# A change to a kernel

A Trainium2 kernel in raw Bass. Each change is traced through the code before it is run; then its result is given, and at the end why.

## The inputs

From the reference program:

~~~python
kernel_name = 'mk_xattn_seq_d2_seqx_r8_e5b3ff'
~~~

The reference program's inputs, by name, type and shape:

~~~text
x: float32 [8, 56, 256]
ctx_2048: float32 [8, 1500, 256]
mask_BxS2_bf1: bool [8, 1500]
L0_xattn_ln1_scale: float32 [256]
L0_xattn_ln1_offset: float32 [256]
L0_xattn_wq1: float32 [256, 2048]
L0_xattn_bq1: float32 [2048]
L0_xattn_wk1: float32 [256, 2048]
L0_xattn_bk1: float32 [2048]
L0_xattn_wv1: float32 [256, 2048]
L0_xattn_bv1: float32 [2048]
L0_xattn_wo1: float32 [2048, 256]
L0_xattn_bo1: float32 [256]
L0_xattn_bias_k1: float32 [1, 1, 16, 128]
L0_xattn_bias_v1: float32 [1, 1, 16, 128]
L0_xattn_ln2_scale: float32 [256]
L0_xattn_ln2_offset: float32 [256]
L0_xattn_wq2: float32 [256, 2048]
L0_xattn_bq2: float32 [2048]
L0_xattn_wk2: float32 [256, 2048]
L0_xattn_bk2: float32 [2048]
L0_xattn_wv2: float32 [256, 2048]
L0_xattn_bv2: float32 [2048]
L0_xattn_wo2: float32 [2048, 256]
L0_xattn_bo2: float32 [256]
L0_xattn_bias_k2: float32 [1, 1, 16, 128]
L0_xattn_bias_v2: float32 [1, 1, 16, 128]
L0_xattn_ln_mlp_scale: float32 [256]
L0_xattn_ln_mlp_offset: float32 [256]
L0_xattn_w_fc1: float32 [256, 1024]
L0_xattn_b_fc1: float32 [1024]
L0_xattn_w_fc2: float32 [1024, 256]
L0_xattn_b_fc2: float32 [256]
L1_xattn_Wq: float32 [256, 256]
L1_xattn_Wk: float32 [256, 256]
L1_xattn_Wv: float32 [256, 256]
L1_xattn_Wo: float32 [256, 256]
L1_xattn_ln_gamma: float32 [256]
L1_xattn_ln_beta: float32 [256]
L1_xattn_gate: float32 [1]
~~~

## The kernel

This version passes the check below. Parts that the changes do not touch are left out, as marked.

~~~python
from contextlib import ExitStack
import concourse.bass as bass
from concourse import mybir
ALU = mybir.AluOpType
ACT = mybir.ActivationFunctionType
F32 = mybir.dt.float32
F16 = mybir.dt.float16
BF16 = mybir.dt.bfloat16
U8 = mybir.dt.uint8
AX_X = mybir.AxisListType.X
B, Q, D, T, H, F = 8, 56, 256, 1500, 16, 1024
P = 128
DC = D // P
NQ = B * Q
R = H * Q
RT = R // P
NT = -(-T // P)
TC = NT * P
LAST = T - (NT - 1) * P
TILES = B * RT
QP = NQ // 4
NB = 3
CW = T // NB
TPB = NT // NB
# ... lines 25 to 30 left out
NW = H // HW
# ... lines 32 to 72 left out
def build(nc, x_t, ctx_nat, ctx_t, ctx_p, mask, pack, vrows, gate, wq, wk, wv, wo, wkv2, wq2, wo2, w1, w2, scratch, out):
    es = ExitStack()
    with es:
        def sb(name, shape, dt=F32):
            return es.enter_context(nc.sbuf_tensor(name, shape, dt))
        def sem(name):
            return es.enter_context(nc.semaphore(name))
        qc = sb("qc", [P, B, DC * R])
        qs16 = qc[:, :, :].bitcast(F16).rearrange("p b (s c r) -> p b s c r", s=2, c=DC)
        ctxT = sb("ctxT", [P, 2, 2, DC, TC], F16)
# ... lines 83 to 90 left out
        at = 2 * NT * UNIT // 2
# ... lines 92 to 116 left out
        probT = arena.bitcast(F16).rearrange("p (x r) -> p x r", x=2 * NT)
        prob = sb("prob", [P, 2, T + 4])
        WSL = DC * HPC * P
        at = 4 * WSL
# ... lines 121 to 123 left out
        at = 4 * WSL
        ph = arena[:, at:at + 2 * TC].bitcast(F16).rearrange("p (i n) -> p i n", i=2)
        at += 2 * TC
        pT = arena[:, at:at + 2 * TC].bitcast(F16).rearrange("p (i j r) -> p i j r", i=2, j=2 * NT)
        at += 2 * TC
# ... lines 129 to 150 left out
        ident16 = dmean[:, 0:P // 2].bitcast(F16)
# ... lines 152 to 163 left out
        at = 2 * NW * STEP
# ... lines 165 to 168 left out
        aph = flat[:, at:at + 2 * TC].bitcast(F16).rearrange("p (i n) -> p i n", i=2)
        ctxA = ctxT[:, 0, :, :, :].rearrange("p s c t -> p (s c t)").rearrange("p (s k c t) -> p s k c t", s=2, k=PIECES, c=DC)
        spare = ctxT[:, 1, :, :, :].rearrange("p s c t -> p (s c t)")
        wkv = spare[:, 0:2 * DC * UNIT].rearrange("p (s c e) -> p s c e", s=2, c=DC)
        wqa = spare[:, 2 * DC * UNIT:4 * DC * UNIT].bitcast(F32).rearrange("p (c w e) -> p c w e", c=DC, w=NW)
        woa = spare[:, 4 * DC * UNIT:6 * DC * UNIT].bitcast(F32).rearrange("p (w e) -> p w e", w=NW)
        kvraw = core[:, 0:DC * UNIT].rearrange("p (c e) -> p c e", c=DC)
        kvg = core[:, DC * UNIT:2 * DC * UNIT].rearrange("p (c e) -> p c e", c=DC)
        attnT = small[:, 0:NW * NQ].rearrange("p (w n) -> p w n", w=NW)
        hm = sb("hm", [P, HW])
        vbias = sb("vbias", [P, NW])
        SC = es.enter_context(nc.psum_tensor("SC", [P, 6 * 512], F32))
        S = [SC[:, i * 512:(i + 1) * 512] for i in range(NB)]
        TB = [SC[:, i * 512:(i + 1) * 512] for i in (3, 4)]
        M = SC[:, 5 * 512:6 * 512]
        PV = [es.enter_context(nc.psum_tensor(f"PV{i}", [P, 512], F32)) for i in range(2)]
        rs = S[0][:, 8:8 + NQ]
        VAR = [S[0], TB[0]]
        in_x = sem("in_x")
        mean_const = sem("mean_const")
        wo_half = sem("wo_half")
        var_half = sem("var_half")
        var_sum = sem("var_sum")
        f2_half = sem("f2_half")
        in_gate = sem("in_gate")
        in_kv = sem("in_kv")
        kv_scaled = sem("kv_scaled")
        wv2_ready = sem("wv2_ready")
        kv_mean = sem("kv_mean")
        kv_centred = sem("kv_centred")
        kv_hi = sem("kv_hi")
        kv_lo = sem("kv_lo")
# ... lines 201 to 206 stand in the diff
        as_score = sem("as_score")
        as_max = sem("as_max")
        as_exp = sem("as_exp")
        as_inv = sem("as_inv")
        as_scale = sem("as_scale")
        aph_hi = sem("aph_hi")
        aph_lo = sem("aph_lo")
        apth_full = [sem(f"apth_full{k}") for k in range(2)]
        aptl_full = [sem(f"aptl_full{k}") for k in range(2)]
        apv_done = sem("apv_done")
        attn_ready = sem("attn_ready")
        vb_mm = sem("vb_mm")
        vb_ready = sem("vb_ready")
        aw_mm = sem("aw_mm")
        ew_mm = sem("ew_mm")
        y_ready = sem("y_ready")
        in_pack = sem("in_pack")
        w_full = [sem(f"w_full{k}") for k in range(4)]
        stage_full = [sem(f"stage_full{k}") for k in range(4)]
        stage_free = sem("stage_free")
        mask_full = sem("mask_full")
        mask_ready = sem("mask_ready")
        const_ready = sem("const_ready")
        bkd_ready = sem("bkd_ready")
        bvd_ready = sem("bvd_ready")
        bvm_ready = sem("bvm_ready")
        mean_ready = sem("mean_ready")
        xc_ready = sem("xc_ready")
        sq_ready = sem("sq_ready")
        var_ready = sem("var_ready")
# ... lines 237 to 258 left out
        aq_lo = sem("aq_lo")
# ... lines 260 to 308 left out
        f1_lo = sem("f1_lo")
        h_hi = sem("h_hi")
        x_biased = sem("x_biased")
        bd_step = sem("bd_step")
        bq_scaled = sem("bq_scaled")
        def slot_uses(l, b, natural):
            return 2 * B * l + 2 * b + (2 if natural else 1) if l < 2 else 4 * B + b + 1
        chunks = []
        W_Q, W_O = [], []
        for l in range(2):
            W_Q.append(len(chunks))
            for n in range(2 * WCH):
                chunks.append(((wq, wk)[n % 2][l][n // 2], ((q_mm, H * l + HPC * (n // 2 + 1)),
                                                               (qp_mm, DC * (H * l + HPC * (n // 2 + 1))))[n % 2]))
            W_O.append(len(chunks))
            for n in range(2 * WCH):
                chunks.append(((wv, wo)[n % 2][l][n // 2], ((ah_mm, H * l + HPC * (n // 2) + 1),
                                                               (wo_mm, H * l + HPC * (n // 2 + 1)))[n % 2]))
        W_M = len(chunks)
        chunks += [((w1, w2)[n % 2][n // 2], ((f1_mm, f2_mm)[n % 2], 4 * (n // 2 + 1))) for n in range(4)]
        def split_of(i):
            n = i // 2
            w = chunks[n][0].shape[1] // 2
            part = slice(i % 2 * w, (i % 2 + 1) * w)
            to = [w16[:, n % 4, s, part] for s in range(2)]
            return [wring[:, n % 4, part]] + to
        HEAD_KV = {1: 0, 2: 1, 3: 2, 4: 3, 5: 4}
        LN_UNITS = [[0, 1, 2], [3, 4], [5, 6, 7]]
        FIRST_MLP_UNIT = 8
        MLP_UNITS = [9, 10, 11, 12, 13, 14, 15]
# ... lines 339 to 345 stand in the diff
        def slot_units(y):
            b, s = divmod(y, RT)
            return [NT * (b + 1) + j for j in SLOT_UNITS[s] if 0 <= y and NT * (b + 1) + j < NT * B]
        def turned_unit(y):
            b, s = divmod(y, RT)
            return NT * (b + 1) + SLOT_TURN[s] if s in SLOT_TURN and b + 1 < B else None
        def turns_through(n):
            b, j = divmod(n, NT)
            return TURNS * (b - 1) + 1 + list(SLOT_TURN.values()).index(j)
        def kt_count(b, k):
            return 16 * sum(1 for c in range(b + 1) if by_transfer(PIECES * c + k))
        def by_tensor(n):
            return n >= NT and n % NT in SLOT_TURN.values()
        def by_transfer(g):
            return [n for n in range(JP * g, JP * (g + 1)) if not by_tensor(n)]
        def query_bank(w):
            return (PV + TB[0:1] + PV[0:1])[w]
        def at_slot(table, y):
            b, s = divmod(y, RT)
            if s not in table:
                return None
            back, w = table[s]
            return (b + back, w) if 0 <= b + back < B else None
        def unit_bank(n, y):
            if n < FIRST_MLP_UNIT:
                return (M, S[1], PV[0][:, :], PV[1][:, :])[n % 4]
            if n < PRE_UNITS:
                return (M, S[1])[n % 2]
            return ([M] + TB)[(n - PRE_UNITS) % NB]
        def key_slot(n):
            return (VSLOTS + n % KSLOTS) * UNIT
        def unit_out(n, half):
            v, k = n % VSLOTS * UNIT, (VSLOTS + n % KSLOTS) * UNIT
            both = core16[:, v:v + 2 * (k - v)].rearrange("p (i n) -> p i n", i=2)[:, :, 0:UNIT]
# ... lines 380 to 385 stand in the diff
            v = n % VSLOTS * UNIT
            return core16[:, v + w * P:v + (w + 1) * P]
        def scores_of(y):
            return SC[:, 0:T]
        def col(name, c):
            a = PACK[name] + c
            return pk[:, a:a + 1]
        SETS = ((S[0], S[1], S[2]), (TB[0], TB[1], M))
        def head_bank(h):
            return (S[0], S[1], S[2], TB[1], M)[h % (HEADS_AHEAD + 1)]
        def key_bank(h, c):
            return PV[c] if h % 2 or h == H - 2 else S[c]
        def width(c):
            return LAST if c == NT - 1 else P
        block = es.enter_context(nc.Block())
        @block.sync
        def _(sp):
            def weights(lo, hi):
                for n in range(lo, hi):
                    if n >= 4:
                        sp.wait_ge(w_lo, 2 * (n - 3))
                    src = chunks[n][0]
                    sp.dma_start(wring[:, n % 4, 0:src.shape[1]], src).then_inc(w_full[n % 4], 16)
            def piece(l, b, k, natural):
                if l < 2:
                    n = 8 * (B * l + b) + (4 if natural else 0) + k
                    if n >= 4:
                        sp.wait_ge(stage_free, n - 3)
                    if B * l + b > B and not natural:
                        sp.wait_ge(stats_done, 4 * (b - 1) + k + 1)
# ... lines 416 to 442 left out
            def turn_high(t):
# ... lines 444 to 447 left out
                sp.dma_start_transpose(pT[:, i, 0:NT, :], ph[:, i, 0:TC]).then_inc(pth_full[i], 16)
            def turn_low(t):
                i = t % 2
                sp.wait_ge(ph_lo, t + 1)
                sp.dma_start_transpose(pT[:, i, NT:2 * NT, :], ph[:, i, TC:2 * TC]).then_inc(ptl_full[i], 16)
            def turn_average(t):
                g, s = divmod(t, RT)
# ... lines 455 to 470 left out
            def turn_keys(g):
                b, k = divmod(g, PIECES)
# ... lines 473 to 479 left out
            def turn_audio(y):
                b, s = divmod(y, RT)
                i = y % 2
                sp.wait_ge(aph_hi, y + 1)
                if b > 0:
                    sp.wait_ge(apv_done, NW * (b - 1) + LAST_WINDOW[s] + 1)
                sp.dma_start_transpose(probT[:, 0:NT, s * P:(s + 1) * P], aph[:, i, 0:TC]).then_inc(apth_full[i], 16)
                sp.wait_ge(aph_lo, y + 1)
                sp.dma_start_transpose(probT[:, NT:2 * NT, s * P:(s + 1) * P], aph[:, i, TC:2 * TC])\
                    .then_inc(aptl_full[i], 16)
# ... lines 490 to 498 left out
            def attention(l):
# ... lines 500 to 502 left out
                for x in range(TILES + LAG + 1):
                    b, s = divmod(x, RT)
# ... lines 505 to 518 left out
                            token_row(l, b + 1)
                        if 2 <= x < 6:
                            weights(W_O[l] + x - 2, W_O[l] + x - 1)
            sp.dma_start(xT[:, :, :], x_t).then_inc(in_x, 16)
            sp.dma_start(pk[:, :], pack).then_inc(in_pack, 16)
            sp.dma_start(vr[:, :, :, :], vrows).then_inc(in_pack, 16)
            weights(0, 4)
            for k in range(PIECES):
                piece(0, 0, k, False)
            sp.dma_start(tg[:, 0:1], gate.broadcast_to([P, 1])).then_inc(in_gate, 16)
            weights(4, 8)
            for k in range(PIECES):
                piece(0, 0, k, True)
            for k in range(PIECES):
                piece(0, 1, k, False)
            attention(0)
            piece(1, 1, RT - 1 - PIECES, False)
            weights(W_O[0] + 7, W_O[0] + 8)
            weights(W_Q[1], W_Q[1] + 8)
            attention(1)
            piece(2, 1, RT - 1 - PIECES, False)
            piece(2, 1, 3, False)
            weights(W_O[1] + 7, W_O[1] + 8)
            mask_load(0)
            sp.dma_start(wqa.rearrange("p c w e -> p (c w e)"), wq2).then_inc(in_qo, 16)
            sp.dma_start(woa.rearrange("p w e -> p (w e)"), wo2).then_inc(in_qo, 16)
            weights(W_M, len(chunks))
            for g in range(PIECES):
                turn_keys(g)
            for y in range(RT * B + 1):
# ... lines 549 to 555 stand in the diff
                if s == 0 and b + 1 < B:
                    mask_load(b + 1)
            for c in range(DC):
                sp.wait_ge(y_ready, c + 1)
                sp.dma_start(out[:, c, 0:EARLY], xT[:, c, 0:EARLY]).then_inc(out_done, 16)
            for c in range(DC):
                sp.wait_ge(y_ready, DC + c + 1)
                sp.dma_start(out[:, c, EARLY:NQ], xT[:, c, EARLY:NQ]).then_inc(out_done, 16)
            sp.wait_ge(out_done, 2 * 16 * DC)
        @block.gpsimd
        def _(pool):
            steps = [0]
            def link(ins):
                steps[0] += 1
                ins.then_inc(pool_step, 1)
                pool.wait_ge(pool_step, steps[0])
            nc.gpsimd.memset(dmean[:, :], 1.0 / D).then_inc(mean_const, 1)
            nc.gpsimd.memset(one[:, :], 1.0)
            nc.gpsimd.memset(rowbuf[:, 0:R], 0.0)
            nc.gpsimd.memset(epsc[:, 0:1], EPS)
            nc.gpsimd.memset(epsc[:, 1:2], EPS * W_SCALE ** 2)
            nc.gpsimd.memset(ptok, 0.0).then_inc(ptok_pad, 1)
            link(nc.gpsimd.memset(onehot[:, :], 0.0))
            for r in TOK_ROWS:
                link(nc.gpsimd.affine_select(out=onehot[:, :], in_=onehot[:, :], compare_op=ALU.not_equal, fill=1.0, base=-r,
                                             pattern=[[-1, H]], channel_multiplier=1))
            link(nc.gpsimd.memset(ident[:, :], 0.0))
            nc.gpsimd.affine_select(out=ident[:, :], in_=ident[:, :], compare_op=ALU.not_equal, fill=1.0, base=0,
                                    pattern=[[-1, P]], channel_multiplier=1).then_inc(const_ready, 1)
            pool.wait_ge(in_pack, 32)
# ... lines 586 to 613 left out
            def split(g, natural):
                l, b = divmod(g, B)
# ... lines 616 to 654 left out
            def spread_queries(b):
                if b >= 2:
                    pool.wait_ge(as_score, RT * (b - 1))
                else:
                    pool.wait_ge(aq_lo, NW)
# ... lines 660 to 665 left out
            def between_tiles(y):
                pool.wait_ge(aph_lo, max(1, y))
# ... lines 668 to 692 left out
        def _(pe):
            def mm(o, a, c, start, stop, skip=False):
                return nc.tensor.matmul(o, a, c, start=start, stop=stop, skip_group_check=skip)
            def layer_norm(n, fill):
                if n == 0:
                    pe.wait_ge(in_x, 16)
                for c in range(DC):
                    if n > 0:
                        pe.wait_ge(x_ready, DC * (n - 1) + c + 1)
                    ins = mm(S[2][:, 0:NQ], dmean[:, :], xT[:, c, :], c == 0, c == DC - 1)
# ... lines 703 to 706 left out
                for c in range(DC):
                    pe.wait_ge(sq_ready, DC * n + c + 1)
                    for j in range(NQ // QP):
                        ins = mm(VAR[c][0:QP, j:j + 1], sq[:, c, j * QP:(j + 1) * QP], dmean[:, 0:1], True, True)
# ... lines 711 to 715 left out
                for j in range(NQ // QP):
                    ins = mm(rs[:, j * QP:(j + 1) * QP], std[0:QP, 4 + j:5 + j].broadcast_to([QP, P]),
# ... lines 718 to 720 left out
            def keep_clock(count):
                for _ in range(count):
                    mm(TB[1][:, 0:P], dmean[:, :], dmean[:, :], True, True)
# ... lines 724 to 727 left out
            def mm3(o, a, c, start, stop):
                for n, (i, j) in enumerate(PASSES):
                    ins = mm(o, a(i), c(j), start and n == 0, stop and n == 2)
                return ins
            def first_product(o, n, chunk, width):
                for c in range(DC):
                    w = weights_in(chunk, c).rearrange("p s (c n) -> p s c n", c=DC)
                    pe.wait_ge(h_hi, DC * n + c + 1)
                    for i in range(2):
                        mm(o, w[:, i, c, 0:width], hT[:, 0, c, :], c == 0 and i == 0, False)
                for c in range(DC):
                    w = weights_in(chunk, c).rearrange("p s (c n) -> p s c n", c=DC)
                    pe.wait_ge(h_ready, DC * n + c + 1)
                    ins = mm(o, w[:, 0, c, 0:width], hT[:, 1, c, :], False, c == DC - 1)
                return ins
            def query_projection(l):
# ... lines 744 to 772 left out
                def token_score(h):
                    if l == 0 and h == 0:
                        pe.wait_ge(const_ready, 4)
                    for i in range(2):
                        ins = mm(M[2 * QUAD * i:2 * QUAD * (i + 1), 0:NQ], bkm[:, l, h, :, :].rearrange("p i g -> p (i g)"),
# ... lines 778 to 788 left out
                scores(l, 0, NB - 1)
# ... lines 790 to 793 left out
                for c in range(NB - 1):
# ... lines 795 to 798 left out
            def scores(l, x, only=None):
                b, s = divmod(x, RT)
# ... lines 801 to 804 left out
                for c in range(NB) if only is None else (only,):
# ... lines 806 to 809 left out
                    bank = SETS[t % 2][c]
                    n = 0
                    for d in range(DC):
                        for qi, ci in PASSES:
                            ins = mm(bank[:, 0:CW], qs16[:, b, qi, d, s * P:(s + 1) * P],
                                     ctxT[:, par, ci, d, c * CW:(c + 1) * CW], n == 0, n == 3 * DC - 1)
                            n += 1
                    if c < NB - 1:
# ... lines 818 to 822 left out
            def token_column(l, x):
                b, s = divmod(x, RT)
                par = b % 2
                bank = SETS[(TILES * l + x) % 2][NB - 1]
# ... lines 827 to 830 left out
                ins = mm(bank[:, CW:CW + 1], tokrow[:, par, s * P:(s + 1) * P], one[:, :],
                         False, True, skip=True)
                ins.then_inc(score_ready, 1)
            def weigh(l, x):
                b, s = divmod(x, RT)
# ... lines 836 to 844 left out
                for j in range(NT):
                    w = width(j)
                    for ci in range(2):
                        mm(PV[i][:, 0:D], pT[0:w, i, j, :], nat[0:w, par, ci, j, :], j == 0 and ci == 0, False)
                pe.wait_ge(ptl_full[i], 16 * (t // 2 + 1))
                for j in range(NT):
                    w = width(j)
                    ins = mm(PV[i][:, 0:D], pT[0:w, i, NT + j, :], nat[0:w, par, 0, j, :], False, j == NT - 1)
# ... lines 853 to 860 left out
                        nc.tensor.transpose(TB[0][0:TILES, 0:P], ptokc[:, :], ident[:, :]).then_inc(tok_turned, 1)
                        keep_clock(4)
                        for h in range(1, HEADS_IN_TAIL):
                            head(l, h)
                    if x >= LAG:
                        weigh(l, x - LAG)
            def unit(n, y):
                b, j = divmod(n, NT)
                k = j // JP
                if j % JP == 0:
                    pe.wait_ge(stage_free, 16 * B + PIECES * b + k + 1)
                if n == 0:
                    pe.wait_ge(kv_lo, DC)
                if 4 <= n < FIRST_MLP_UNIT:
                    pe.wait_ge(m_lo, n - 3)
                if FIRST_MLP_UNIT <= n < PRE_UNITS:
                    pe.wait_ge(m_lo, n - 1)
                if n == PRE_UNITS:
                    pe.wait_ge(m_lo, PRE_UNITS)
                if n == PRE_UNITS + 1:
                    pe.wait_ge(aq_lo, NW - 1)
                if n >= PRE_UNITS + NB:
                    pe.wait_ge(m_lo, n - 2)
                i = 0
                for d in range(DC):
                    for ai, wi in PASSES:
                        ins = mm(unit_bank(n, y), ctxA[:, ai, k, d, j % JP * P:(j % JP + 1) * P], wkv[:, wi, d, :],
                                 i == 0, i == 3 * DC - 1)
                        i += 1
                ins.then_inc(m_mm, 1)
# ... lines 891 to 897 stand in the diff
                for w in range(NW):
# ... lines 899 to 904 stand in the diff
                if y == 0:
                    pe.wait_ge(m_lo, PRE_UNITS)
                else:
                    pe.wait_ge(as_max, y)
                for c in range(NB):
                    at = c * 512
                    if s == 0:
                        for k in range(c, c + 2):
                            by_pe = [n for n in range(NT * b + JP * k, NT * b + JP * (k + 1)) if by_tensor(n)]
                            if by_pe:
                                pe.wait_ge(kp_full, turns_through(by_pe[-1]))
                            if len(by_pe) < JP:
                                pe.wait_ge(kt_full[k], kt_count(b, k))
                    o = SC[:, at:at + 512].rearrange("p (j t) -> p j t", t=P)
                    n, last = 0, 2 * len(WINDOWS[s]) - 1
                    for w in WINDOWS[s]:
                        r0 = OFF[w] + s * P - BASE[w]
                        for i in range(2):
                            ins = mm(o, qbd[:, b % 2, i, r0:r0 + P], kst[:, b % 2, c * TPB:(c + 1) * TPB, w, :],
                                     n == 0, n == last)
                            n += 1
                ins.then_inc(as_score, 1)
            def audio_query(w):
                if w == NW - 1:
                    pe.wait_ge(aq_lo, 1)
                for c in range(DC):
                    pe.wait_ge(x_ready, 2 * DC + c + 1)
                    ins = mm(query_bank(w)[:, 0:NQ], wqa[:, c, w, :], xT[:, c, :], c == 0, c == DC - 1)
                ins.then_inc(aq_mm, 1)
            def audio_average(b, w):
                n = NW * b + w
                y = RT * b + FIRST_TILE[w]
                if n >= 1:
                    pe.wait_ge(attn_ready, n - 1 if b == B - 1 and w > 0 else n)
                if w == 1 and b == B - 1:
                    pe.wait_ge(kp_full, TURNS * (B - 1))
                if n == 0:
# ... lines 942 to 950 stand in the diff
                        for h in range(HW):
                            own = slice(2 * KA * h, 2 * KA * (h + 1))
                            c = w * WR + h * Q
                            ins = mm(average_bank(b, w)[own, 0:Q], v[0:r, own], probT[0:r, i * NT + j, c:c + Q],
                                     j == 0 and i == 0, j == NT - 1 and i == 1)
                ins.then_inc(apv_done, 1)
            def audio_attention():
                for y in range(RT * B + 3):
                    if 0 < y < RT * B:
                        audio_scores(y)
                    if y == 1:
                        audio_query(NW - 1)
                    for n in slot_units(y)[0:1]:
                        unit(n, y)
                    if turned_unit(y) is not None:
                        turn_unit(turned_unit(y))
                    if at_slot(SLOT_WINDOWS, y):
# ... lines 968 to 976 stand in the diff
                    ins = mm(TB[m][:, 0:EARLY], woa[:, w, m * P:(m + 1) * P], attnT[:, w, 0:EARLY], w == 0, w == NW - 1)
                ins.then_inc(ew_mm, 1)
            def head(l, h):
                last = RT * (B - 1) + ((h + 1) * Q - 1) // P
                for i in range(2):
                    pe.wait_ge(av_full[i], 16 * ((TILES * l + last + 2 - i) // 2))
                if h == 0:
                    pe.wait_ge(exp_done, 3 * TILES * (l + 1))
                if h > HEADS_AHEAD:
                    pe.wait_ge(ah_lo, H * l + h - HEADS_AHEAD)
                j = h % HPC
                o = head_bank(h)[:, 0:NQ]
                for c in range(DC):
                    w = weights_in(W_O[l] + h // HPC * 2, c).rearrange("p s (c n) -> p s c n", c=DC)
                    mm3(o, lambda i: w[:, i, c, j * KD:(j + 1) * KD], lambda i: qs16[:, :, i, c, h * Q:(h + 1) * Q],
                        c == 0, False)
            def output_projection(l):
                def token_value(h):
                    if h == 0:
                        pe.wait_ge(bvm_ready, l + 1)
                        pe.wait_ge(ptok_ready, l + 1)
                    mm(head_bank(h)[:, 0:NQ], bvm[:, h, :], ptok16, False, True).then_inc(ah_mm, 1)
                def out(h):
                    w = weights_in(W_O[l] + h // HPC * 2 + 1).rearrange("p s (j n) -> p s j n", j=HPC)
                    pe.wait_ge(ah_lo, H * l + h + 1)
                    if h == 0:
                        pe.wait_ge(av_lo, TILES * (l + 1))
                    for c in range(DC):
                        ins = mm3(PV[c][:, 0:NQ], lambda i: w[:, i, h % HPC, c * P:(c + 1) * P],
                                  lambda i: hring[:, h % 4, i, :], h == 0, h == H - 1)
# ... lines 1007 to 1012 left out
                for h in range(H):
# ... lines 1014 to 1018 left out
                    if l == 1 and h == 0:
# ... lines 1020 to 1022 left out
                        for c in range(DC):
                            ins = mm(TB[0], dmean[:, :], kvg[:, c, :], c == 0, c == DC - 1)
                        ins.then_inc(kv_mean, 1)
                    if l == 1 and h == H - 2:
                        pe.wait_ge(kv_centred, DC)
                        pe.wait_ge(wv2_ready, 1)
                        for w in range(NW):
                            for c in range(DC):
                                ins = mm(TB[0][:, w:w + 1], wv2[:, c, w * P:(w + 1) * P], col("beta", c), c == 0, c == DC - 1)
# ... lines 1032 to 1087 left out
            pe.wait_ge(as_max, RT * B)
            for w in range(NW):
                pe.wait_ge(attn_ready, NW * (B - 1) + w + 1)
                for m in range(DC):
                    ins = mm((M, S[0])[m][:, 0:Q], woa[:, w, m * P:(m + 1) * P], attnT[:, w, EARLY:NQ], w == 0, w == NW - 1)
# ... lines 1093 to 1095 left out
        def _(act):
# ... lines 1097 to 1115 left out
            def weights_high(i):
# ... lines 1117 to 1121 left out
                nc.scalar.activation(hi, raw, ACT.Copy, scale=W_SCALE).then_inc(w_hi, 1)
            def query_projection(l):
# ... lines 1124 to 1130 left out
                for h in range(H + 1):
# ... lines 1132 to 1135 left out
                    if h == H - 1:
                        act.wait_ge(tok_scores, l + 1)
                        nc.scalar.activation(tok_hl[:, 0, :], M[0:H, 0:NQ], ACT.Copy, scale=QK_SCALE)\
# ... lines 1139 to 1141 left out
                    if h > 0:
                        for c in range(DC):
# ... lines 1144 to 1146 left out
                            nc.scalar.activation(o, key_bank(h - 1, c)[:, 0:NQ].rearrange("p (b q) -> p b q", b=B),
                                                 ACT.Copy, scale=QK_SCALE).then_inc(qp_hi, 1)
            def exponentiate(l, t, c):
                i = t % 2
                w = CW + 1 if c == NB - 1 else CW
# ... lines 1152 to 1157 left out
            def probs_high(t):
# ... lines 1159 to 1162 left out
                nc.scalar.activation(ph[:, i, 0:T], prob[:, i, 0:T], ACT.Copy, scale=UP).then_inc(ph_hi, 1)
            def average_high(t):
# ... lines 1165 to 1169 left out
                nc.scalar.activation(av[:, i, 0:D], PV[i][:, 0:D], ACT.Copy, scale=rsc[:, t % 4, 1:2]).then_inc(av_hi, 1)
            def attention(l):
                for x in range(TILES + LAG + 1):
# ... lines 1173 to 1175 left out
                    if x < TILES:
                        for c in range(NB):
# ... lines 1178 to 1184 left out
                    if x == TILES + LAG - 1:
                        act.wait_ge(tok_turned, l + 1)
                        nc.scalar.activation(tokT, TB[0][0:TILES, 0:P], ACT.Copy).then_inc(tok_moved, 1)
# ... lines 1188 to 1192 left out
            def unit_high(n, y):
# ... lines 1194 to 1197 left out
                elif n >= KSLOTS:
                    b, k = divmod(g - 2, PIECES)
                    act.wait_ge(kt_full[k], kt_count(b, k))
                if n >= VSLOTS:
                    act.wait_ge(apv_done, NW * ((n - VSLOTS) // NT + 1))
                nc.scalar.activation(unit_out(n, 0), unit_in(unit_bank(n, y)), ACT.Copy, scale=rstd[:, n:n + 1])\
                    .then_inc(m_hi, 1)
            def turned_keys(n):
                b, j = divmod(n, NT)
                act.wait_ge(kp_mm, turns_through(n))
                if b >= 2:
                    act.wait_ge(as_score, RT * (b - 1))
                nc.scalar.activation(kst[:, b % 2, j, :, :].rearrange("p w t -> p (w t)"), PV[1][:, :],
                                     ACT.Copy).then_inc(kp_full, 1)
            def query_high(w):
                act.wait_ge(aq_mm, w + 1)
                nc.scalar.activation(qhl[:, w, 0, :], query_bank(w)[:, 0:NQ], ACT.Copy, scale=-KA ** -0.5)\
                    .then_inc(aq_hi, 1)
            def audio_exponentiate(y):
                i = y % 2
                act.wait_ge(as_max, y + 1)
                nc.scalar.activation(prob[:, i, 0:T], prob[:, i, 0:T], ACT.Exp, scale=-1.0, bias=mx3[:, i, 0:1],
                                     accum_out=sum3[:, i, 0:1]).then_inc(as_exp, 1)
            def audio_high(y):
                i = y % 2
                act.wait_ge(as_scale, y + 1)
                if y >= 2:
                    act.wait_ge(apth_full[i], 16 * (y // 2))
                nc.scalar.activation(aph[:, i, 0:T], prob[:, i, 0:T], ACT.Copy, scale=rsc[:, y % 4, 1:2]).then_inc(aph_hi, 1)
            def pick_average(b, w):
                n = NW * b + w
# ... lines 1229 to 1234 stand in the diff
                    .then_inc(mask_sum, 1)
            def mask_addend(b, par):
                act.wait_ge(mask_term, 4 * b + 4)
                nc.scalar.activation(maskb[:, par, :], mask8[:, :], ACT.Identity, scale=-MASKED,
                                     bias=anym[:, 3:4]).then_inc(mask_ready, 1)
            def audio_attention():
                for y in range(RT * B + 4):
                    b, s = divmod(y, RT)
                    if 0 < y <= RT * B:
# ... lines 1244 to 1249 stand in the diff
                        audio_exponentiate(y)
                    if y == 1:
                        query_high(NW - 1)
                    for n in slot_units(y)[0:1]:
                        unit_high(n, y)
                    if turned_unit(y) is not None:
                        turned_keys(turned_unit(y))
                    if s == 2 and b + 1 < B:
                        mask_row(b + 1, (b + 1) % 2)
                    if s == 6 and b + 1 < B:
                        mask_addend(b + 1, (b + 1) % 2)
            def output_projection(l):
                act.wait_ge(tok_in, 48 * (l + 1))
                nc.scalar.activation(ptok16, ptok, ACT.Copy, scale=TOK_SCALE).then_inc(ptok_hi, 1)
                for h in range(H):
                    act.wait_ge(ah_mm, H * l + h + 1)
                    if h >= 4:
                        act.wait_ge(wo_mm, H * l + h - 3)
                    nc.scalar.activation(hring[:, h % 4, 0, :], head_bank(h)[:, 0:NQ], ACT.Identity,
                                         bias=col(("bv", l), h)).then_inc(ah_hi, 1)
                    if l == 1 and h == 2:
                        act.wait_ge(ln_step, 4)
                        nc.scalar.activation(rstd[:, :], stt[:, 0, :], ACT.Sqrt, scale=W_SCALE ** 2, bias=epsc[:, 1:2])\
                            .then_inc(sd_ready, 1)
                    if l == 1 and h in (4, 5):
                        c = h - 4
                        act.wait_ge(kv_centred, c + 1)
                        nc.scalar.activation(wkv[:, 0, c, :], kvg[:, c, :], ACT.Copy, scale=W_SCALE).then_inc(kv_hi, 1)
                    if l == 1 and h == H - 1:
                        act.wait_ge(vb_mm, 1)
                        nc.scalar.activation(vbias[:, :], TB[0][:, 0:NW], ACT.Copy, scale=0.5).then_inc(vb_ready, 1)
# ... lines 1281 to 1319 left out
        def _(dve):
            def layer_norm(n, fill=lambda at: None):
                dve.wait_ge(mean_ready, n + 1)
                for c in range(DC):
                    ins = nc.vector.tensor_tensor(xc[:, c, :], xT[:, c, :], S[2][:, 0:NQ], ALU.subtract)
# ... lines 1325 to 1347 left out
            def head_low(h, bank, ready, n, bias, done):
                dve.wait_ge(ready, n)
                nc.vector.scalar_tensor_tensor(hring[:, h % 4, 1, :], bank[:, 0:NQ], bias, hring[:, h % 4, 0, :],
# ... lines 1351 to 1382 left out
            def first_maximum(l):
                t = TILES * l
                dve.wait_ge(early_scores, l + 1)
                nc.vector.tensor_reduce(mx3[:, 0, NB - 1:NB], SETS[0][NB - 1][:, 0:CW], AX_X, ALU.max).then_inc(max_part, 1)
                for c in range(NB - 1):
                    dve.wait_ge(score_ready, 3 * t + c + 1)
                    nc.vector.tensor_reduce(mx3[:, 0, c:c + 1], SETS[0][c][:, 0:CW], AX_X, ALU.max).then_inc(max_part, 1)
                dve.wait_ge(score_ready, 3 * t + NB)
                nc.vector.tensor_copy(mx3[:, 0, NB:NB + 1], SETS[0][NB - 1][:, CW:CW + 1]).then_inc(token_max, 1)
                dve.wait_ge(max_part, 3 * t + NB)
                dve.wait_ge(token_max, l + 1)
                nc.vector.tensor_reduce(nmax[:, 0, :], mx3[:, 0, 0:NB + 1], AX_X, ALU.max, negate=True)\
# ... lines 1395 to 1450 left out
            def maximum(t, c):
                w = CW + 1 if c == NB - 1 else CW
# ... lines 1453 to 1455 left out
            def audio_minimum(y):
                b, i = y // RT, y % 2
                dve.wait_ge(as_score, y + 1)
                nc.vector.tensor_tensor_reduce(
                    out=prob[:, i, 0:T], in0=scores_of(y), in1=maskb[:, b % 2, :], scale=1.0, scalar=3.0e38,
                    op0=ALU.add, op1=ALU.min, accum_out=mx3[:, i, 0:1]).then_inc(as_max, 1)
# ... lines 1462 to 1467 left out
            def audio_low(y):
                i = y % 2
                dve.wait_ge(aph_hi, y + 1)
                if y >= 2:
                    dve.wait_ge(aptl_full[i], 16 * (y // 2))
                nc.vector.scalar_tensor_tensor(aph[:, i, TC:TC + T], prob[:, i, 0:T], rsc[:, y % 4, 1:2], aph[:, i, 0:T],
                                               ALU.mult, ALU.subtract).then_inc(aph_lo, 1)
            def row_maximum(t):
                i = t % 2
                dve.wait_ge(max_part, 3 * t + 3)
                nc.vector.tensor_reduce(nmax[:, i, :], mx3[:, i, 0:NB], AX_X, ALU.max, negate=True)\
                    .then_inc(negmax_ready, 1)
            def total(t):
                dve.wait_ge(exp_done, 3 * t + 3)
                nc.vector.tensor_reduce(rsum[:, t % 2, 0:1], sum3[:, t % 2, 0:NB], AX_X, ALU.add).then_inc(sum_ready, 1)
# ... lines 1483 to 1491 left out
            def probs_low(t):
# ... lines 1493 to 1496 left out
                nc.vector.scalar_tensor_tensor(ph[:, i, TC:TC + T], prob[:, i, 0:T], UP, ph[:, i, 0:T],
# ... lines 1498 to 1523 left out
            def attention(l):
                for x in range(TILES + LAG + 1):
                    b, s = divmod(x, RT)
# ... lines 1527 to 1537 left out
                    if x == TILES:
                        for i in range(2):
                            weights_low(2 * W_O[l] + i)
                    if 0 < x < TILES and x not in (1, TILES - 1):
                        maximum(t, 1)
                    if 1 <= x <= TILES:
                        scales(t - 1)
                    if 0 < x < TILES and x not in (1, TILES - 1):
                        maximum(t, 2)
                        row_maximum(t)
                    if x == LAG + 1:
                        bias_stream(f"bo{l}")
                    if x == LAG and l == 0:
                        r = TOK_ROWS[1]
                        dve.wait_ge(bd_step, 3)
                        nc.vector.tensor_tensor(bvd16[r:r + H, :, :], bvd[r:r + H, :, :], bvd16[r:r + H, :, :],
                                                ALU.subtract).then_inc(bvd_ready, 1)
                    if x > LAG:
                        average_low(t - LAG - 1)
                    if x < TILES and s >= 3 and B - 1 <= g < 2 * B - 1:
                        context_stats(g - B + 1, s - 3)
                    if x == TILES + LAG - 1:
                        for i in range(2, 6):
                            weights_low(2 * W_O[l] + i)
            def add_output(l):
                dve.wait_ge(x_biased, l + 1)
                for c in range(DC):
                    if c == 0:
                        dve.wait_ge(wo_half, l + 1)
                    else:
# ... lines 1568 to 1573 stand in the diff
                    dve.wait_ge(ready, c + 1)
                    nc.vector.scalar_tensor_tensor(xT[:, c, n0:n1], banks[c][:, 0:n1 - n0], tg[:, 1:2], xT[:, c, n0:n1],
                                                   ALU.mult, ALU.add).then_inc(y_ready, 1)
            def audio_attention():
                for y in range(RT * B + 1):
                    b, s = divmod(y, RT)
                    if b < B:
                        if s == 0:
                            dve.wait_ge(mask_ready, b + 1)
                        audio_minimum(y)
                    if y == 0:
                        query_rest(NW - 2)
# ... lines 1586 to 1591 stand in the diff
                    if b < B:
                        audio_scale(y)
                    if y == 1:
                        query_rest(NW - 1)
                    for n in slot_units(y)[0:1]:
                        unit_low(n, y)
                    if s == 4 and b + 1 < B:
                        mask_term_of(b + 1)
            def first_fill(at):
                if at < 2:
                    weights_low(2 * W_Q[0] + at)
                    if at == 1:
                        dve.wait_ge(in_pack, 32)
                else:
                    for i in (2, 3):
                        weights_low(2 * W_Q[0] + i)
            layer_norm(0, first_fill)
            query_projection(0)
            attention(0)
            output_projection(0)
            add_output(0)
            layer_norm(1)
            query_projection(1)
            attention(1)
            output_projection(1)
            add_output(1)
            def ln_units(at):
                for n in LN_UNITS[at]:
                    unit_low(n, None)
            layer_norm(2, ln_units)
            for f in range(FC):
# ... lines 1623 to 1639 left out
                if f == 4:
                    nc.vector.tensor_copy(ident16, ident[:, :]).then_inc(ident_ready, 1)
# ... lines 1642 to 1656 left out
            def query_rest(w):
                bank = query_bank(w)
                dve.wait_ge(aq_hi, w + 1)
                nc.vector.scalar_tensor_tensor(qhl[:, w, 1, :], bank[:, 0:NQ], -KA ** -0.5, qhl[:, w, 0, :],
                                               ALU.mult, ALU.subtract).then_inc(aq_lo, 1)
                dve.wait_ge(aq_lo, w + 1)
# ... lines 1663 to 1669 left out
            add_audio((M, S[0]), aw_mm, EARLY, NQ)
_L0 = "L0_xattn_"
_L1 = "L1_xattn_"
def kernel(**inputs):
# ... lines 1674 to 1697 left out
    arrays = {
        "x_t": a["x"].reshape(NQ, DC, P).transpose(2, 1, 0),
        "ctx_nat": np.pad(ctx, ((0, 0), (0, TC - T), (0, 0))).reshape(B, NT, P, D).transpose(0, 2, 1, 3)
        .reshape(B, P, NT * D),
        "ctx_t": ctx.reshape(B, T, DC, P).transpose(0, 3, 2, 1).reshape(B, P, DC * T),
        "ctx_p": np.pad(ctx, ((0, 0), (0, TC - T), (0, 0))).reshape(B, PIECES, PW, DC, P).transpose(0, 4, 1, 3, 2)
# ... lines 1704 to 1733 left out
~~~

## The check

Each version is built for the chip and then run in the instruction-level simulator with its race detector on. The run must end, and the outputs must be finite and agree with the reference within bounds. A version can fail by a data race, a semaphore race, a deadlock, NaN or inf, wrong values, a read of memory that it has not written, or a refusal by the build. The simulator fills memory that was never written with NaN and refuses most reads of bytes that still belong to an earlier tile. The race detector takes semaphore waits and drains, with what follows from them, as order. Queue order serves between TensorE's matmuls and transposes, except in the row-tile case below; on another engine it does not order a compute instruction's write after an earlier compute instruction's read, whatever the distance. It also counts as data races, when nothing orders them, two engines on one PSUM bank and 32-partition quadrant, reads included; two matmuls from different row tiles of one tiling mode into one bank and quadrant; and two Pool instructions in which different Q7 cores both read or both write the same 16 partitions, the cores being counted from each operand's start partition. A wait on an engine's compute instruction covers its earlier compute instructions. Most reads of SBUF or PSUM bytes last written under another tensor's name are refused, padding included.

## Change 1, to the kernel above

~~~diff
--- before.py
+++ after.py
@@ -201,6 +201,9 @@
         ta_hi = sem("ta_hi")
         kt_full = [sem(f"kt_full{k}") for k in range(PIECES)]
         kp_mm = sem("kp_mm")
+        lt_mm = sem("lt_mm")
+        lt_free = sem("lt_free")
+        lt_low = sem("lt_low")
         kp_full = sem("kp_full")
         ident_ready = sem("ident_ready")
         pad_ready = sem("pad_ready")
@@ -339,7 +342,7 @@
         PRE_UNITS = NT + 4
         SLOT_UNITS = [(4, 5), (6,), (7, 8), (9, 10), (11,), (NT, NT + 1), (NT + 2, NT + 3)]
         SLOT_KEYS = {0: 0, 4: 2, 5: 3}
-        SLOT_TURN = {1: 3, 2: 4, 3: 5, 4: 9, 5: 10}
+        SLOT_TURN = {0: 2, 1: 3, 2: 4, 3: 5, 4: 9, 5: 10}
         TURNS = len(SLOT_TURN)
         SLOT_WINDOWS = {1: (-1, 2), 2: (-1, 3), 4: (0, 0), 6: (0, 1)}
         SLOT_PICKS = {0: (-1, 1), 2: (-1, 2), 3: (-1, 3), 5: (0, 0)}
@@ -380,6 +383,10 @@
             return both.rearrange("p i (h s d) -> p i h s d", h=H, s=2)[:, :, :, half, :]
         def unit_in(bank):
             return bank.rearrange("p (i h d) -> p i h d", i=2, h=H)
+        LAST_TILE = RT * B - 1
+        def last_columns(part, c):
+            j = part * NT + c * TPB
+            return probT[:, j:j + TPB, (RT - 1) * P:RT * P]
         def average_bank(b, w):
             return PV[w % 2 if b == B - 1 else 0]
         def values(n, w):
@@ -549,7 +556,7 @@
                 b, s = divmod(y, RT)
                 if s in SLOT_KEYS and b + 1 < B:
                     turn_keys(PIECES * (b + 1) + SLOT_KEYS[s])
-                if y > 0:
+                if 0 < y <= LAST_TILE:
                     turn_audio(y - 1)
                 if s < PIECES and b + 2 < B:
                     piece(2, b + 2, s, False)
@@ -891,7 +898,7 @@
             def turn_unit(n):
                 if turns_through(n) == 1:
                     pe.wait_ge(ident_ready, 1)
-                    pe.wait_ge(aq_lo, NW)
+                    pe.wait_ge(aq_lo, 2)
                 else:
                     pe.wait_ge(kp_full, turns_through(n) - 1)
                 pe.wait_ge(m_lo, n + 1)
@@ -899,6 +906,22 @@
                     ins = mm(PV[1][:, w * P:(w + 1) * P], core16[:, key_slot(n) + w * P:key_slot(n) + (w + 1) * P],
                              ident16, True, True)
                 ins.then_inc(kp_mm, 1)
+            def turn_last(part):
+                i = LAST_TILE % 2
+                if part == 0:
+                    pe.wait_ge(as_max, LAST_TILE + 1)
+                    pe.wait_ge(aph_hi, LAST_TILE + 1)
+                else:
+                    pe.wait_ge(aph_lo, LAST_TILE + 1)
+                for c in range(NB):
+                    if part == 1:
+                        pe.wait_ge(lt_free, c + 1)
+                    for k in range(TPB):
+                        j = c * TPB + k
+                        r = width(j)
+                        at = part * TC + j * P
+                        ins = mm(S[c][0:r, k * P:(k + 1) * P], aph[:, i, at:at + r], ident16, True, True)
+                    ins.then_inc(lt_mm, 1)
             def audio_scores(y):
                 b, s = divmod(y, RT)
                 pe.wait_ge(qbd_ready, WINDOWS[s][-1] + 1 if b == 0 else NW + b)
@@ -942,9 +965,12 @@
                     pe.wait_ge(aq_lo, NW)
                 if w == 0:
                     pe.wait_ge(m_lo, NT * (b + 1))
+                if y == LAST_TILE:
+                    pe.wait_ge(lt_free, NB + 1)
+                    pe.wait_ge(lt_low, NB - 1)
                 for i in range(2):
                     for k in range(2):
-                        pe.wait_ge((apth_full, aptl_full)[i][k], 16 * ((y + 2 - k) // 2))
+                        pe.wait_ge((apth_full, aptl_full)[i][k], 16 * ((min(y, LAST_TILE - 1) + 2 - k) // 2))
                     for j in range(NT):
                         r = width(j)
                         v = values(NT * b + j, w)
@@ -968,9 +994,12 @@
                         audio_average(*at_slot(SLOT_WINDOWS, y))
                     for n in slot_units(y)[1:]:
                         unit(n, y)
+                    if y == RT * B - 2:
+                        early_output(0)
                     if y == RT * B:
-                        for m in range(DC):
-                            early_output(m)
+                        early_output(1)
+                        turn_last(0)
+                        turn_last(1)
             def early_output(m):
                 pe.wait_ge(attn_ready, NW * (B - 1))
                 for w in range(NW):
@@ -1229,6 +1258,19 @@
                 act.wait_ge(apv_done, n + 1)
                 nc.scalar.activation(attnT[:, w, b * Q:(b + 1) * Q], average_bank(b, w)[:, 0:Q], ACT.Identity,
                                      scale=1.0 / PROB_SCALE, bias=vbias[:, w:w + 1]).then_inc(attn_ready, 1)
+            def last_turned(n):
+                part, c = divmod(n, NB)
+                act.wait_ge(lt_mm, n + 1)
+                r = LAST if c == NB - 1 else P
+                if r == P:
+                    nc.scalar.activation(last_columns(part, c), S[c].rearrange("p (j r) -> p j r", j=TPB), ACT.Copy)\
+                        .then_inc(lt_free, 1)
+                else:
+                    nc.scalar.activation(last_columns(part, c)[:, 0:TPB - 1, :],
+                                         S[c].rearrange("p (j r) -> p j r", j=TPB)[:, 0:TPB - 1, :], ACT.Copy)
+                    nc.scalar.activation(last_columns(part, c)[0:r, TPB - 1, :],
+                                         S[c].rearrange("p (j r) -> p j r", j=TPB)[0:r, TPB - 1, :], ACT.Copy)\
+                        .then_inc(lt_free, 1)
             def mask_row(b, par):
                 act.wait_ge(mask_full, 16 * b + 16)
                 nc.scalar.activation(maskb[:, par, :], mask8[:, :], ACT.Copy, accum_out=anym[:, 0:1])\
@@ -1244,6 +1286,9 @@
                         audio_high(y - 1)
                     for n in slot_units(y - 1)[1:]:
                         unit_high(n, y)
+                    if y == RT * B:
+                        for n in range(NB + 1):
+                            last_turned(n)
                     if at_slot(SLOT_PICKS, y):
                         pick_average(*at_slot(SLOT_PICKS, y))
                     if b < B:
@@ -1568,6 +1613,14 @@
                         dve.wait_ge(wo_mm, H * (l + 1))
                     nc.vector.scalar_tensor_tensor(xT[:, c, :], PV[c][:, 0:NQ], W_SCALE ** -2, xT[:, c, :],
                                                    ALU.mult, ALU.add).then_inc(x_ready, 1)
+            def last_turned(c):
+                dve.wait_ge(lt_mm, NB + c + 1)
+                bank, o = S[c].rearrange("p (j r) -> p j r", j=TPB), last_columns(1, c)
+                if c < NB - 1:
+                    nc.vector.tensor_copy(o, bank).then_inc(lt_low, 1)
+                else:
+                    nc.vector.tensor_copy(o[:, 0:TPB - 1, :], bank[:, 0:TPB - 1, :])
+                    nc.vector.tensor_copy(o[0:LAST, TPB - 1, :], bank[0:LAST, TPB - 1, :]).then_inc(lt_low, 1)
             def add_audio(banks, ready, n0, n1):
                 dve.wait_ge(tg_ready, 1)
                 for c in range(DC):
@@ -1586,6 +1639,8 @@
                     if 0 < y <= RT * B:
                         audio_low(y - 1)
                     if y == RT * B:
+                        for c in range(1, NB):
+                            last_turned(c)
                         add_audio(TB, ew_mm, 0, EARLY)
                     for n in slot_units(y - 1)[1:]:
                         unit_low(n, y)
~~~

### Trace

1. The diff, hunk by hunk.
 - New semaphores `lt_mm`, `lt_free`, `lt_low`.
 - `SLOT_TURN` gains `0: 2`, so `TURNS` goes from 5 to 6. This feeds `by_tensor`, `by_transfer`, `kt_count` and `turns_through`.
 - `LAST_TILE` = 55, and `last_columns` views `probT[:, j:j+4, 768:896]`.
 - SP: the last `turn_audio` is now tile 54.
 - PE: the first key turn waits `aq_lo` 2, formerly 4.
 - PE: new `turn_last`, reading `aph[:, 1]` and writing `S[0..2]`.
 - `audio_average`: two new waits, and a cap on the `apth_full`/`aptl_full` waits.
 - PE: `early_output(0)` moves to y=54; at y=56 come `early_output(1)` and both parts of `turn_last`.
 - ACT: `last_turned(n)` for n=0..3 at y=56.
 - DVE: `last_turned(c)` for c=1,2 at y=56, before `add_audio`.

2. Constants: RT=7, NT=12, TC=1536, LAST=92, NB=3, TPB=4, RT*B=56. The windows 0..3 in the slot tables give NW=4, and `key_slot` with `g - 2` matches PIECES=4, JP=3, KSLOTS=6.

3. Added key turn. At y=0 `turned_unit` gives n=12+2=14, and `turns_through(14)`=0+1+0=1. Batch b has counts 6(b-1)+1 to 6(b-1)+6 in slot order 0..5, which is also dictionary order. Seven batches are turned, so `kp_full` ends at 42. The wait `kp_full, TURNS * (B - 1)` also asks 42.

4. Is unit 14 ready at y=0? PRE_UNITS=16, so it is a pre-unit, and `pe.wait_ge(m_lo, n + 1)` asks 15. A middle trip: y=7 turns unit 26, produced as the first unit of slot 6 (`NT + 2` gives 12+14=26). DVE finishes it in its own y=6 trip, after `audio_minimum(6)`, which needs nothing from PE's y=7. No cycle forms.

5. Does `aq_lo` 2 protect PV[1]? `query_bank` is (PV0, PV1, TB0, PV0). PV[1] held query 1, and `query_rest(1)` raises `aq_lo` to 2 after waiting `aq_hi` 2, so ACT's and DVE's reads are both done. The old value 4 would hang at y=0, because `audio_query(NW - 1)` is issued by PE only at y=1. Query 3 uses PV[0]. Older unit uses of PV[1] lie below n=8 and are behind `m_lo` 15.

6. Key slot reuse. Unit 2 shares its slot with unit 8, which is made in slot 2. ACT's `turned_keys` in slot 0 has already waited `kp_mm`, so the overwrite follows PE's read. Units 0 and 1 stay on transfer; `by_transfer` yields two units for piece 0, and `kt_count` still counts one transfer per batch. The body of `turn_keys` is left out, but piece 3 already has a partial list ([11]). `audio_scores` waits both the last PE unit of a piece and `kt_full` when `len(by_pe) < JP`: for piece 0 these are 6(b-1)+1 and its transfer count.

7. ACT's write of `kst[:, b % 2, 2]`. For b>=2 it waits `as_score` at 7(b-1), so every score of batch b-2 has read that half. PE issued those before slot y=7(b-1), so this does not stall. What shares bytes with `kst` before y=0 is not printed.

8. `early_output(0)` at y=54. `attn_ready` 28 is reached by ACT at y=52 (`SLOT_PICKS` 3 is (-1,3)), which needs `apv_done` 28 from PE's y=51. TB[0] was a unit bank, and `audio_average(7,0)` at y=53 has waited `m_lo` 96, so its last readers are done. `ew_mm` still rises 1 then 2, as `add_audio` expects.

9. `turn_last(0)`. `as_max` 56 says DVE has finished reading S for tile 55, and `aph_hi` 56 says the high half is written. For j=11, `aph[:, 1, 1408:1500]` has 92 columns, so no padding is read. The output is `S[2][0:92, 384:512]`. Stationary [128, r] and moving `ident16` [128, 128] are both fp16, and the product is the transpose. Each matmul is its own start/stop group. The Trainium skill says `first_mm` clears the bank's bits and not its data, so neighbouring blocks in one bank survive.

10. `turn_last(1)`. It waits `aph_lo` 56, then `lt_free` 1, 2, 3 for S[0], S[1], S[2]. ACT gives those after n=0, 1, 2. PE rewrites S[1] while ACT reads at most S[2]. ACT's n=3 waits `lt_mm` 4 and reads S[0]; DVE waits 5 and 6 and reads S[1], S[2]. These are separate banks, so could any pair meet in one bank? The increments sit on the last matmul of each bank, and matmuls complete in program order, so no.

11. Could y=56 hang? PE part 1 needs DVE's `audio_low(55)`, placed before DVE's `last_turned`, and ACT's n=0..2, which need only part 0. ACT's later pick (7,1) needs `apv_done` 30 from PE's y=55. No cycle appears.

12. Older contents of the `probT` columns 768:896. Batch 6 is their last reader. ACT waited `apv_done` 28 at pick (6,3). DVE's `lt_mm` waits cover earlier PE matmuls, those averages included. The old transfer writes were waited for by PE before reading. `turn_audio(54)` writes columns 640:768 only.

13. Coverage. ACT writes parts (0,0), (0,1), (0,2), (1,0); DVE writes (1,1), (1,2). The last block is written in rows 0:92, and `audio_average` reads `probT[0:r, ...]` with r=92. The split copies avoid the unwritten PSUM rows 92..127. Both engines may read PSUM and write fp16 to SBUF.

14. `FIRST_TILE` is left out. Window 3 spans columns 672:896, and the old wait had to include tile 55 without exceeding the transfers made, so its y is 55. It then waits `lt_free` 4 and `lt_low` 2, which cover all six copies. Window 2 spans 448:672 and never touches tile 6. The capped waits at 54 ask 16*28 and 16*27, exactly the transfers issued. `audio_high(55)` and `audio_low(55)` ask 16*27, also reachable.

15. Final output. `M, S[0]` are written after `audio_average(7,3)`, hence after `lt_free` 4, ACT's last read of S[0]. PV[1] for window 3 waits `attn_ready` 30, which covers pick (7,1).

16. Weighing. No fault is found. The riskiest new access is the direct write of `probT` by ACT and DVE, closed by `pe.wait_ge(lt_free, NB + 1)` with `pe.wait_ge(lt_low, NB - 1)`, and against older readers by `apv_done` and `lt_mm`. Residual doubt lies in unprinted `turn_keys` and the aliases of `kst`. The forecast is a pass.

Verdict before the run: it passes the check (chance of passing: 80 in 100).

### Result

The version passed the check. It also gave the right result on a Trainium2 chip.

## Why change 1 passed

A near version deadlocked:

~~~text
DeadlockException: Deadlock detected!
simulate(): machine quiescent with 19 timeline(s) still parked — deadlock:
  core 0 I-11184: parked on SemWait { wait: SyncWait { sync_type: semaphore, id: 187, ant_name: Some("aq_lo"), wait_mode: sem_ge_imm, wait_value: Some(4), wait_reg: None }, receive_overhead_ns: 12 }
  core 0 I-1302: parked on SemWait { wait: SyncWait { sync_type: semaphore, id: 131, ant_name: Some("aph_hi"), wait_mode: sem_ge_imm, wait_value: Some(1), wait_reg: None }, receive_overhead_ns: 0 }
[cut]
~~~

From that version to this one:

~~~diff
--- before.py
+++ after.py
@@ -899,5 +899,5 @@
                 if turns_through(n) == 1:
                     pe.wait_ge(ident_ready, 1)
-                    pe.wait_ge(aq_lo, NW)
+                    pe.wait_ge(aq_lo, 2)
                 else:
                     pe.wait_ge(kp_full, turns_through(n) - 1)
~~~

The easiest place to break was the key turn added in slot 0. At y=0 PE turns unit 14, and `turns_through(14)` is 1, so it takes the branch with the `aq_lo` wait. The fourth increment of `aq_lo` comes from `query_rest(NW - 1)` on DVE, which waits `aq_hi` 4. That comes from `query_high(NW - 1)` on ACT, which waits `aq_mm` 4, and that comes from `audio_query(NW - 1)`, which PE issues only at `y == 1`, after this turn. `pe.wait_ge(aq_lo, 2)` breaks the cycle. It is also enough: PV[1] held query 1, and the second `aq_lo` follows both reads of it.

The near version kept `pe.wait_ge(aq_lo, NW)`, with NW=4. Its message shows I-11184 parked on `aq_lo` with value 4, likely this PE wait. ACT then waits in `turned_keys` for `kp_mm` 1 and never reaches `audio_high(0)` of its y=1 trip, which explains I-1302 parked on `aph_hi` 1, though the message does not name its engine.

The rule comes from the code: each engine runs its stream in order, so a wait must not need a later instruction of that stream. In the passing kernel the first turn stood in slot 1, after `audio_query(NW - 1)`, so 4 was reachable.

The trace in hindsight. The forecast was right. Step 5 decided it: it found both halves, that 2 protects PV[1] and that 4 hangs at y=0, and the near run bears out the second.

Step 13 is false in "the unwritten PSUM rows 92..127": `audio_scores` had written all 128 rows and 512 columns of S[2], so those rows hold old scores; only `turn_last` leaves them alone. Nothing depended on it. Step 10 is too narrow in "ACT reads at most S[2]": `lt_mm` 4 comes with the last matmul into S[0], so while PE rewrites S[1] ACT may already be at n=3, reading S[0]; that is another bank again, so its conclusion stands.

The counts in steps 3, 8, 10, 14 and 15 (42, 28, lt_mm 4 to 6, 16*28 and 16*27, 30) recount correctly.

Step 14 inferred y=55 because `FIRST_TILE` is left out. Steps 6 and 7 left the body of `turn_keys` and the aliases of `kst` open; the pass settles those doubts for this version.

To carry over. When a step is moved to an earlier loop trip, check for each of its waits that no increment it counts on needs an instruction issued later on the same engine, and lower the count only to what still covers every reader of the reused bank.
